# A change to a kernel

A Trainium2 kernel in Tile for eight cores. Each change is traced through the code before it is run; then its result is given, and at the end why.

## The inputs

From the reference program:

~~~python
kernel_name = 'mk_recurrent_d2_jaxref_r8_f7e1cc'
~~~

The reference program's inputs, by name, type and shape, before any split over the cores:

~~~text
L0_attn_x: bfloat16 [4, 256, 256]
L0_attn_Wq: bfloat16 [256, 256]
L0_attn_Wk: bfloat16 [256, 256]
L0_attn_Wv: bfloat16 [256, 256]
L0_attn_Wo: bfloat16 [256, 256]
L0_ffn_router_weight: bfloat16 [16, 256]
L0_ffn_router_bias: bfloat16 [16]
L0_ffn_gate_up_proj: bfloat16 [16, 256, 512]
L0_ffn_gate_up_proj_bias: bfloat16 [16, 512]
L0_ffn_down_proj: bfloat16 [16, 256, 256]
L0_ffn_down_proj_bias: bfloat16 [16, 256]
L1_attn_Wqk: bfloat16 [256, 256]
L1_attn_bqk: bfloat16 [256]
L1_attn_Wv: bfloat16 [256, 256]
L1_attn_bv: bfloat16 [256]
L1_attn_Wu: bfloat16 [256, 256]
L1_attn_bu: bfloat16 [256]
L1_attn_Wo: bfloat16 [256, 256]
L1_attn_bo: bfloat16 [256]
L1_attn_ln_g: bfloat16 [256]
L1_attn_ln_b: bfloat16 [256]
L1_ffn_router_w: bfloat16 [256, 32]
L1_ffn_w_gate: bfloat16 [32, 256, 96]
L1_ffn_w_up: bfloat16 [32, 256, 96]
L1_ffn_w_down: bfloat16 [32, 96, 256]
L1_ffn_ws_gate: bfloat16 [256, 512]
L1_ffn_ws_up: bfloat16 [256, 512]
L1_ffn_ws_down: bfloat16 [512, 256]
~~~

## The kernel

This version passes the check below. Parts that the changes do not touch are left out, as marked.

~~~python
import numpy as np
import ml_dtypes
from concourse import mybir
import concourse.bass as bass
AF = mybir.ActivationFunctionType
AL = mybir.AluOpType
AX = mybir.AxisListType
ET = mybir.EngineType
BF = mybir.dt.bfloat16
F16 = mybir.dt.float16
F32 = mybir.dt.float32
NEG = -1.0e30
# ... lines 13 to 20 left out
def _tables():
    bf = ml_dtypes.bfloat16
    ident = np.eye(128)
    blk = (np.arange(128)[:, None] // 16 == np.arange(128)[None, :] // 16)
    t16 = np.concatenate([ident, blk], 1).astype(np.float16)
    swap = np.zeros((128, 128))
    e = np.arange(128)
    swap[(e // 16) * 16 + (e % 16 + 8) % 16, e] = 1.0
    ip = np.concatenate([ident, swap], 1).astype(bf)
# ... lines 30 to 42 stand in the diff
        q = 2 * np.arange(64) + p
        m = np.where(key[None, 0:128] <= q[:, None], 0.0, NEG)
        msk[p, 0:64, 0:128] = m
        msk[p, 64:128, 0:128] = m
        msk[p, :, 128:192] = m.T
        for k in range(8):
            sele[p, 8 * p + k, k, :] = 1.0
    sel16 = np.zeros((16, 16, 128))
    for j in range(16):
        sel16[j, j, :] = -1.0
    return t16, ip, csf, msk.astype(bf), sele, sel16.astype(bf)
def kernel(tc, ins, outs):
    nc = tc.nc
    V, S, G, T, SP = nc.vector, nc.scalar, nc.gpsimd, nc.tensor, nc.sync
    t16_n, ip_n, csf_n, msk_n, sele_n, sel16_n = _tables()
    t16_d = nc.inline_tensor(t16_n, name="t16")
    ip_d = nc.inline_tensor(ip_n, name="ip")
    csf_d = nc.inline_tensor(csf_n, name="csf")
    msk_d = nc.inline_tensor(msk_n, name="msk")
    sele_d = nc.inline_tensor(sele_n, name="sele")
    sel16_d = nc.inline_tensor(sel16_n, name="sel16")
    pid = nc.partition_id()
    par = pid % 2
    rap = (pid + 1) % 2
    pair = (pid // 2) * 2
    mate = pair + rap
    with (
        tc.sbuf_pool(name="sb", bufs=1) as sb,
        tc.sbuf_pool(name="wk", bufs=3) as wk,
        tc.psum_pool(name="ps", bufs=1) as pp,
    ):
# ... lines 74 to 82 stand in the diff
            return sb.tile(shape, dt, name=name)
        oth_all = st([128, 8, 256], BF, "oth_all")
# ... lines 85 to 131 stand in the diff
        xo = st([128, 256], BF, "xo")
        SP.dma_start(out=xo[:], in_=ins["L0_attn_x"][0, bass.ds(par, 128, step=2), :])
        wqk1 = wsq("L1_attn_Wqk")
        wvu1 = st([128, 2, 512], BF, "wvu1")
        SP.dma_start(out=wvu1[:, :, 0:256], in_=ins["L1_attn_Wv"][:, :].rearrange("(c p) d -> p c d", p=128))
        SP.dma_start(out=wvu1[:, :, 256:512], in_=ins["L1_attn_Wu"][:, :].rearrange("(c p) d -> p c d", p=128))
        brow = st([1, 1024], BF, "brow")
        for i, n in enumerate(["L1_attn_bqk", "L1_attn_bv", "L1_attn_bu", "L1_attn_bo"]):
            SP.dma_start(out=brow[:, 256 * i:256 * i + 256], in_=ins[n][:].unsqueeze(0))
        wr1 = st([128, 2, 32], BF, "wr1")
        SP.dma_start(out=wr1[:], in_=ins["L1_ffn_router_w"][:, :].rearrange("(c p) d -> p c d", p=128))
        wg1 = st([128, 16, 4, 96], BF, "wg1")
        wu1 = st([128, 16, 4, 96], BF, "wu1")
        wd1 = st([128, 24, 256], BF, "wd1")
        wgr = ins["L1_ffn_w_gate"][:, :, :].rearrange("(k u) (p c) i -> (u p) k (c i)", u=2, c=4)
        wur = ins["L1_ffn_w_up"][:, :, :].rearrange("(k u) (p c) i -> (u p) k (c i)", u=2, c=4)
        wdr = ins["L1_ffn_w_down"][:, :, :].rearrange("e i h -> (e i) h").rearrange("(f p) h -> p f h", p=128)
        wsg = st([128, 2, 512], BF, "wsg")
# ... lines 150 to 169 stand in the diff
        G.memset(wrm[:], 0.0)
        onesb = st([1, 128], BF, "onesb")
        G.memset(onesb[:], 1.0)
        vv = st([128, 2, 16, 17], F16, "vv")
        G.memset(vv[:, :, :, 16:17], 1.0)
# ... lines 175 to 177 left out
        ):
            sems = list(cc.sems)
            AG = dict(repeat="R p f -> S p R f")
            def xchg(i, out, in_):
                inc = cc.remote_dma_broadcast_einops(out, in_, remote_sem=sems[i], **AG)
# ... lines 183 to 213 stand in the diff
                                op0=AL.subtract, op1=AL.mult)
            pt = pM(F16)
            ptv = pt[:, 0:512].rearrange("p (c k) -> p c k", c=2)
            for t in range(2):
                for c in range(2):
# ... lines 219 to 235 stand in the diff
                    V.max(out=t8[:, t], in_=lg[:, t])
                nm = st([128, nt], F32, name + "nm")
                V.tensor_scalar(out=nm[:], in0=t8[:, :, 0], scalar1=-1.0, scalar2=None, op0=AL.mult)
                ex = st([128, nt, n], F32, name + "ex")
                for t in range(nt):
                    S.activation(out=ex[:, t], in_=lg[:, t], func=AF.Exp, bias=nm[:, t:t + 1])
                return t8, ex
            def router_b(lg, t8, ex, n, nt, name):
                me = st([128, nt, n], F32, name + "me")
                sm = st([128, nt], F32, name + "sm")
                for t in range(nt):
                    V.scalar_tensor_tensor(out=me[:, t], in0=lg[:, t], scalar=t8[:, t, 3:4], in1=ex[:, t], op0=AL.is_ge,
                                           op1=AL.mult, accum_out=sm[:, t:t + 1])
                rc = st([128, nt], F32, name + "rc")
                V.reciprocal(rc[:], sm[:])
                o = st([128, nt, n], F16, name + "o")
                for t in range(nt):
                    V.tensor_scalar(out=o[:, t], in0=me[:, t], scalar1=rc[:, t:t + 1], scalar2=None, op0=AL.mult)
                return o
            lg = pM()
            lgv = lg[:, 0:32].rearrange("p (t e) -> p t e", t=2)
            for t in range(2):
# ... lines 258 to 315 stand in the diff
                    for f in range(2):
                        for c in range(2):
                            T.matmul(dst[:, 256 * f:256 * f + 256],
# ... lines 319 to 329 stand in the diff
                    if on_act:
# ... lines 331 to 336 stand in the diff
                V.tensor_scalar(out=gm[:], in0=gl[:], scalar1=float(SILU_CAP), scalar2=None, op0=AL.min)
                h = wk.tile([128, 512], F16, name="h")
                V.tensor_tensor(out=h[:], in0=u2[:], in1=gm[:], op=AL.mult)
                hs = st([128, 2, 256], F16, f"hs{e}")
                (G if pool_mul else V).tensor_tensor(out=hs[:], in0=h[:].rearrange("p (f t) -> p f t", f=2),
                                                     in1=scb[:, e:e + 1].broadcast_to([128, 2, 256]), op=AL.mult)
                hss[e] = hs
            def moe_down(e):
                for o in (1, 0):
# ... lines 346 to 475 stand in the diff
            px = pM(F16)
            for c in range(2):
                T.transpose(px[:, 128 * c:128 * c + 128], xn1[:, 128 * c:128 * c + 128], id16)
            mine1 = st([128, 2, 128], F16, "mine1")
            V.tensor_copy(mine1[:].rearrange("p c q -> p (c q)"), px[:, 0:256])
            px4 = pM(F16)
            xn4 = xn1[:].rearrange("t (p c) -> t c p", c=4)
            for c in range(4):
# ... lines 484 to 499 stand in the diff
            eq = st([128, 256], F32, "eq")
            S.activation(out=eq[:], in_=pq[:, 0:256], func=AF.Exp)
            t81, ex1 = router_a(lg1v, 32, 1, "r1")
            eq2 = st([128, 256], F32, "eq2")
            V.tensor_scalar(out=eq2[:], in0=eq[:], scalar1=1.0, scalar2=-1.0, op0=AL.min, op1=AL.add)
            qk = st([128, 256], BF, "qk")
            V.scalar_tensor_tensor(out=qk[:], in0=pq[:, 0:256], scalar=0.0, in1=eq2[:], op0=AL.max, op1=AL.add)
            cmb = router_b(lg1v, t81, ex1, 32, 1, "r1")[:, 0]
            hw = st([128, 32, 96], BF, "hw")
            hT = st([128, 24, 128], BF, "hT")
            z1 = pZ()
            def m1_gu(q):
                t = {}
                for w, nm in ((wg1, "g"), (wu1, "u")):
                    a, b = pM(), pM()
                    for c in range(4):
                        for u, dst in ((0, a), (1, b)):
                            T.matmul(dst[:, 0:384].rearrange("p (k i) -> p k i", i=96), x4[64 * u:64 * u + 64, c],
                                     w[64 * u:64 * u + 64, 4 * q:4 * q + 4, c], start=(c == 0), stop=(c == 3))
# ... lines 519 to 582 stand in the diff
                             start=(i == 0), stop=(i == 1))
            gu_ = st([128, 256], BF, "gu_")
            V.tensor_tensor(out=gu_[:], in0=vu[:, 256:512], in1=lng[:], op=AL.mult)
# ... lines 586 to 611 stand in the diff
            V.tensor_tensor(out=y1[:], in0=g1[:], in1=ps1[:, 0:256], op=AL.mult)
            ob = st([128, 256], BF, "ob")
            V.tensor_tensor(out=ob[:], in0=y1[:], in1=x1[:], op=AL.add)
# ... lines 615 to 617 left out
            SP.dma_start(out=ov[:, 0:2], in_=fv[:, 0:2])
            S.dma_start(out=ov[:, 2:4], in_=fv[:, 2:4])
~~~

## The check

Each version is built for the chip and then run in the instruction-level simulator with its race detector on. The run must end, and the outputs must be finite and agree with the reference within bounds. A version can fail by a data race, a semaphore race, a deadlock, NaN or inf, wrong values, a read of memory that it has not written, or a refusal by the build. The simulator fills memory that was never written with NaN and refuses most reads of bytes that still belong to an earlier tile. Tile gives a tile its slot at its first write; tiles of one tag take their slots in the order in which the code first writes them, while other ready work may be reordered; a deadlock over slots is found when the kernel is built.

## Change 1, to the kernel above

~~~diff
--- before.py
+++ after.py
@@ -30,13 +30,13 @@
     i = np.arange(128) % 8
     sign = np.where((np.arange(128) % 16) // 8 == 0, -1.0, 1.0)
     inv = 1.0 / 10000.0 ** (i / 8.0)
-    colm = (np.arange(128)[:, None] // 16 == np.arange(8)[None, :]).astype(np.float64)
-    csf = np.zeros((128, 520), np.float32)
-    key = np.array([128 * s + 2 * k + u for s in range(2) for u in range(2) for k in range(64)])
+    colm = (np.arange(128)[:, None] // 16 % 2 == np.arange(2)[None, :]).astype(np.float64)
+    csf = np.zeros((128, 514), np.float32)
+    key = np.arange(256)
     ang = inv[:, None] * key[None, :]
     csf[:, 0:256] = np.cos(ang)
     csf[:, 256:512] = np.sin(ang) * sign[:, None]
-    csf[:, 512:520] = colm
+    csf[:, 512:514] = colm
     msk = np.zeros((2, 128, 192))
     sele = np.zeros((2, 16, 8, 128), np.float16)
     for p in range(2):
@@ -74,9 +74,7 @@
         def ps(tag, bufs, dt):
             return pp.tile([128, 512 if dt == F32 else 1024], dt, tag=tag, bufs=bufs, name="p" + tag)
         def pM(dt=F32):
-            return ps("M", 4, dt)
-        def pT(dt=F32):
-            return ps("T", 3, dt)
+            return ps("M", 7, dt)
         def pZ(dt=F32):
             return ps("Z", 1, dt)
         def st(shape, dt, name):
@@ -85,47 +83,50 @@
         kv_all = st([128, 8, 256], BF, "kv_all")
         fin = st([128, 8, 256], BF, "fin")
         xt = st([128, 2, 256], BF, "xt")
-        xr = ins["L0_attn_x"][0].rearrange("(s i o) d -> o i s d", s=2, o=2)
-        SP.dma_start(out=xt[0:64], in_=xr[0])
-        S.dma_start(out=xt[64:128], in_=xr[1])
+        SP.dma_start(out=xt[:], in_=ins["L0_attn_x"][0].rearrange("(s p) d -> p s d", p=128))
         ip = st([128, 256], BF, "ip")
-        SP.dma_start(out=ip[:], in_=ip_d[:, :])
+        S.dma_start(out=ip[:], in_=ip_d[:, :])
         idb = ip[:, 0:128]
-        t16 = st([128, 256], F16, "t16")
-        S.dma_start(out=t16[:], in_=t16_d[:, :])
-        id16 = t16[:, 0:128]
-        blk = t16[:, 128:256]
         def wsq(name, eng=SP):
             t = st([128, 2, 256], BF, "w_" + name)
             eng.dma_start(out=t[:], in_=ins[name][:, :].rearrange("(c p) d -> p c d", p=128))
             return t
         wk_ = wsq("L0_attn_Wk")
+        t16 = st([128, 256], F16, "t16")
+        S.dma_start(out=t16[:], in_=t16_d[:, :])
+        id16 = t16[:, 0:128]
+        blk = t16[:, 128:256]
         wq_ = wsq("L0_attn_Wq")
         wr = st([16, 256], BF, "wr")
-        SP.dma_start(out=wr[:], in_=ins["L0_ffn_router_weight"][:, :])
+        S.dma_start(out=wr[:], in_=ins["L0_ffn_router_weight"][:, :])
+        gub = st([8, 512], BF, "gub")
+        S.dma_start(out=gub[:], in_=ins["L0_ffn_gate_up_proj_bias"][:, :])
         rb = st([1, 16], BF, "rb")
         SP.dma_start(out=rb[:], in_=ins["L0_ffn_router_bias"][:].unsqueeze(0))
-        csf = st([128, 520], F32, "csf")
-        SP.dma_start(out=csf[:], in_=csf_d[:, :])
-        gub = st([128, 8, 2, 2], BF, "gub")
-        gubr = ins["L0_ffn_gate_up_proj_bias"][:, :].rearrange("e (f p g) -> p e f g", p=128, g=2)
-        for f in range(2):
-            SP.dma_start(out=gub[:, :, f], in_=gubr[:, :, f])
         wgu = st([128, 8, 2, 512], BF, "wgu")
         wd = st([128, 8, 2, 256], BF, "wd")
-        def ld_e(e):
+        def ld_g(e):
             SP.dma_start(out=wgu[:, e], in_=ins["L0_ffn_gate_up_proj"][e].rearrange("(c p) f -> p c f", p=128))
+        def ld_d(e):
             SP.dma_start(out=wd[:, e], in_=ins["L0_ffn_down_proj"][e].rearrange("(f p) h -> p f h", p=128))
-        ld_e(0)
+        csf = st([128, 514], F32, "csf")
+        SP.dma_start(out=csf[:], in_=csf_d[:, :])
+        ld_g(0)
         wv_ = wsq("L0_attn_Wv")
         sele = st([16, 8, 128], F16, "sele")
         SP.dma_start(out=sele[:], in_=sele_d[bass.ds(par, 1), :, :, :].rearrange("a p e f -> p (a e) f"))
+        ld_g(1)
         msk = st([128, 192], BF, "msk")
         SP.dma_start(out=msk[:], in_=msk_d[bass.ds(par, 1), :, :].rearrange("a p f -> p (a f)"))
         sel16 = st([16, 16, 128], BF, "sel16")
         SP.dma_start(out=sel16[:], in_=sel16_d[:, :, :])
-        for e in range(1, 8):
-            ld_e(e)
+        ld_d(0)
+        ld_g(2)
+        ld_d(1)
+        for e in range(3, 8):
+            ld_g(e)
+            ld_d(e - 1)
+        ld_d(7)
         wo_ = wsq("L0_attn_Wo")
         db = st([16, 256], BF, "db")
         SP.dma_start(out=db[:], in_=ins["L0_ffn_down_proj_bias"][:, :])
@@ -150,20 +151,14 @@
         wsu = st([128, 2, 512], BF, "wsu")
         lng = st([128, 256], BF, "lng")
         lnb = st([128, 256], BF, "lnb")
-        for q in range(4):
+        def ld_q(q):
             ks = slice(4 * q, 4 * q + 4)
             SP.dma_start(out=wg1[:, ks].rearrange("p k c i -> p k (c i)"), in_=wgr[:, ks])
             SP.dma_start(out=wu1[:, ks].rearrange("p k c i -> p k (c i)"), in_=wur[:, ks])
-            if q == 0:
-                SP.dma_start(out=lng[:], in_=ins["L1_attn_ln_g"][:].unsqueeze(0).broadcast_to([128, 256]))
-                SP.dma_start(out=lnb[:], in_=ins["L1_attn_ln_b"][:].unsqueeze(0).broadcast_to([128, 256]))
             SP.dma_start(out=wd1[:, 6 * q:6 * q + 6], in_=wdr[:, 6 * q:6 * q + 6])
-            if q == 1:
-                SP.dma_start(out=wsg[:], in_=ins["L1_ffn_ws_gate"][:, :].rearrange("(c p) d -> p c d", p=128))
-                SP.dma_start(out=wsu[:], in_=ins["L1_ffn_ws_up"][:, :].rearrange("(c p) d -> p c d", p=128))
-        wo1 = wsq("L1_attn_Wo")
-        wsd = st([128, 4, 256], BF, "wsd")
-        SP.dma_start(out=wsd[:], in_=ins["L1_ffn_ws_down"][:, :].rearrange("(c p) d -> p c d", p=128))
+        ld_q(0)
+        SP.dma_start(out=wsg[:], in_=ins["L1_ffn_ws_gate"][:, :].rearrange("(c p) d -> p c d", p=128))
+        SP.dma_start(out=wsu[:], in_=ins["L1_ffn_ws_up"][:, :].rearrange("(c p) d -> p c d", p=128))
         nhalf = st([128, 2], F32, "nhalf")
         G.memset(nhalf[:], -0.5)
         wrm = st([128, 512], BF, "wrm")
@@ -183,31 +178,42 @@
                 cc.wait_inc(sems[i], inc, acquire=[out])
             dum = st([128, 1], F32, "dum")
             S.activation(out=dum[:], in_=nhalf[:, 0:1], func=AF.Exp)
-            wz = pM()
-            for _ in range(10):
-                T.matmul(wz[:], wrm[:, 0:128], wrm[:], start=True, stop=True)
+            def warm(n, w=512):
+                p_ = pM()
+                for _ in range(n):
+                    T.matmul(p_[:, 0:w], wrm[:, 0:128], wrm[:, 0:w], start=True, stop=True)
+            warm(7)
             def ln_stats(src, n, name):
                 stt_ = st([128, n, 6], F32, name + "s")
                 mv = st([128, n, 2], F32, name + "mv")
-                ve = st([128, n], F32, name + "ve")
                 rs = st([128, n], F32, name + "rs")
                 for t in range(n):
                     V.bn_stats(out=stt_[:, t], in_=src(t))
                 for t in range(n):
                     V.bn_aggr(out=mv[:, t], in_=stt_[:, t])
+                ve = st([128, n], F32, name + "ve")
                 V.tensor_scalar(out=ve[:], in0=mv[:, :, 1], scalar1=1e-5, scalar2=None, op0=AL.add)
                 G.tensor_tensor(out=rs[:], in0=ve[:], in1=nhalf[:, 0:n], op=AL.pow)
                 return mv, rs
             mv, rs = ln_stats(lambda t: xt[:, t], 2, "ln0")
-            def wT2(w, name, eng):
+            def wT2(w, name):
                 t = st([128, 2, 2, 2, 128], BF, name)
                 for c in range(2):
-                    p_ = pT()
+                    p_ = pM()
                     for e in range(2):
                         T.matmul(p_[:, 256 * e:256 * e + 256], w[:, e, 128 * c:128 * c + 128], ip[:], start=True, stop=True)
                     S.copy(t[:, c].rearrange("p a b k -> p (a b k)"), p_[:])
                 return t
-            wkT = wT2(wk_, "wkT", S)
+            wkT = wT2(wk_, "wkT")
+            wqT = wT2(wq_, "wqT")
+            pw = pM(BF)
+            for c in range(2):
+                T.transpose(pw[:, 16 * c:16 * c + 16], wr[:, 128 * c:128 * c + 128], idb[0:16, 0:16])
+            gubv = gub[:].rearrange("e (f k g) -> e f k g", f=2, g=2)
+            for f in range(2):
+                for g in range(2):
+                    T.transpose(pw[:, 32 + 16 * f + 8 * g:40 + 16 * f + 8 * g], gubv[:, f, :, g], idb[0:8, 0:8])
+            pgb = pw[:, 32:64].rearrange("p (f g e) -> p e f g", f=2, g=2)
             xn = st([128, 2, 256], F16, "xn")
             for t in range(2):
                 V.tensor_scalar(out=xn[:, t], in0=xt[:, t], scalar1=mv[:, t, 0:1], scalar2=rs[:, t:t + 1],
@@ -219,17 +225,16 @@
                     T.transpose(ptv[:, c, 128 * t:128 * t + 128], xn[:, t, 128 * c:128 * c + 128], id16)
             xT = st([128, 2, 256], F16, "xT")
             xnT = st([128, 2, 256], F16, "xnT")
-            S.copy(xnT[:], ptv)
-            pto = pt[:, 0:512].rearrange("p (c s u i) -> p c s u i", c=2, s=2, u=2)
+            pto = ptv.rearrange("p c (i u) -> p c i u", u=2)
             for o in range(2):
-                V.tensor_copy(xT[:, :, 128 * o:128 * o + 128].rearrange("p c (s i) -> p c s i", s=2).unsqueeze(3),
-                              pto[:, :, :, bass.ds(par if o == 0 else rap, 1), :])
-            pw = pT(BF)
-            for c in range(2):
-                T.transpose(pw[:, 16 * c:16 * c + 16], wr[:, 128 * c:128 * c + 128], idb[0:16, 0:16])
+                V.tensor_copy(xT[:, :, 128 * o:128 * o + 128].unsqueeze(3), pto[:, :, :, bass.ds(par if o == 0 else rap, 1)])
             wrT = st([128, 2, 16], BF, "wrT")
             S.copy(wrT[:], pw[:, 0:32].rearrange("p (c e) -> p c e", c=2))
-            wqT = wT2(wq_, "wqT", S)
+            S.copy(xnT[:], ptv)
+            gbs = st([128, 8, 2], F32, "gbs")
+            V.tensor_scalar(out=gbs[:], in0=pgb[:, :, :, 0], scalar1=1.702, scalar2=None, op0=AL.mult)
+            ub = st([128, 8, 2], F32, "ub")
+            V.tensor_scalar(out=ub[:], in0=pgb[:, :, :, 1], scalar1=1.0, scalar2=None, op0=AL.add)
             def router_a(lg, n, nt, name):
                 t8 = st([128, nt, 8], F32, name + "t8")
                 for t in range(nt):
@@ -258,58 +263,9 @@
                 for c in range(2):
                     T.matmul(lgv[:, t], xT[:, c, 128 * t:128 * t + 128], wrT[:, c], start=(c == 0), stop=False)
                 T.matmul(lgv[:, t], onesb[:], rb[:], start=False, stop=True)
-            cos, sin, colm = csf[:, 0:256], csf[:, 256:512], csf[:, 512:520]
-            def proj(w, v, rhs, n, dst):
-                for m in range(2):
-                    for c in range(2):
-                        T.matmul(dst[:, m], w[:, c, m, v], rhs(c), start=(c == 0), stop=(c == 1))
-            ka, kb = pT(), pT()
-            kav = ka[:].rearrange("p (m k) -> p m k", m=2)
-            kbv = kb[:].rearrange("p (m k) -> p m k", m=2)
-            proj(wkT, 0, lambda c: xnT[:, c], 256, kav)
-            proj(wkT, 1, lambda c: xnT[:, c], 256, kbv)
-            t8, ex = router_a(lgv, 16, 2, "r0")
-            kt1 = st([128, 2, 256], F32, "kt1")
-            kt2 = st([128, 2, 256], F32, "kt2")
-            V.tensor_tensor(out=kt1[:], in0=kav, in1=cos.unsqueeze(1).broadcast_to([128, 2, 256]), op=AL.mult)
-            V.tensor_tensor(out=kt2[:], in0=kbv, in1=sin.unsqueeze(1).broadcast_to([128, 2, 256]), op=AL.mult)
-            kT = st([128, 2, 256], F16, "kT")
-            G.tensor_tensor(out=kT[:], in0=kt1[:], in1=kt2[:], op=AL.add)
-            sc = router_b(lgv, t8, ex, 16, 2, "r0")
-            qab = pT()
-            qav = qab[:].rearrange("p (v m k) -> p v m k", v=2, m=2)
-            for v in range(2):
-                proj(wqT, v, lambda c: xT[:, c, 0:128], 128, qav[:, v])
-            cso = csf[:, 0:512].rearrange("p (v s o i) -> p v s o i", v=2, s=2, o=2)
-            qt = st([128, 2, 2, 128], F32, "qt")
-            for m in range(2):
-                V.tensor_tensor(out=qt[:, :, m].rearrange("p v (s i) -> p v s i", s=2).unsqueeze(3),
-                                in0=qav[:, :, m].rearrange("p v (s i) -> p v s i", s=2).unsqueeze(3),
-                                in1=cso[:, :, :, bass.ds(par, 1), :], op=AL.mult)
-            qT = st([128, 2, 128], F16, "qT")
-            V.tensor_tensor(out=qT[:], in0=qt[:, 0], in1=qt[:, 1], op=AL.add)
-            gbs = st([128, 8, 2], F32, "gbs")
-            V.tensor_scalar(out=gbs[:], in0=gub[:, :, :, 0], scalar1=1.702, scalar2=None, op0=AL.mult)
-            ub = st([128, 8, 2], F32, "ub")
-            V.tensor_scalar(out=ub[:], in0=gub[:, :, :, 1], scalar1=1.0, scalar2=None, op0=AL.add)
-            pst = pM(F16)
-            for t in range(2):
-                T.transpose(pst[0:16, 128 * t:128 * t + 128], sc[:, t], id16)
-            scT = st([16, 256], F16, "scT")
-            V.tensor_copy(scT[:], pst[0:16, 0:256])
-            scTo = scT[:, 0:128]
-            scb = st([128, 8, 256], F16, "scb")
-            def score_bc(k):
-                p_ = pT()
-                for i in range(2):
-                    T.matmul(p_[:, 256 * i:256 * i + 256], sele[:, 2 * k + i], scT[:], start=True, stop=True)
-                S.activation(out=scb[:, 2 * k:2 * k + 2].rearrange("p e t -> p (e t)"), in_=p_[:], func=AF.Copy, scale=1.0 / 1.702)
-            qbd = st([128, 2, 2, 8, 64], F16, "qbd")
-            def qbd_j(j):
-                V.tensor_scalar(out=qbd[:, :, :, j, :], in0=qT[:].rearrange("p c (s q) -> p s c q", s=2),
-                                scalar1=colm[:, j:j + 1], scalar2=None, op0=AL.mult)
             zz = pZ()
             hss = {}
+            scb = st([128, 8, 256], F16, "scb")
             def moe_gu(e):
                 pg, pu = pM(), pM()
                 for dst, gu in ((pg, 0), (pu, 1)):
@@ -319,11 +275,13 @@
                                      wgu[:, e, c, 256 * f:256 * f + 256].rearrange("p (k g) -> p k g", g=2)[:, :, gu],
                                      xT[:, c], start=(c == 0), stop=(c == 1))
                 return pg, pu
-            def moe_el(e, pg, pu, on_act, pool_mul):
+            def moe_g(e, pg):
                 gl = wk.tile([128, 512], F16, name="gl")
                 for f in range(2):
                     S.activation(out=gl[:, 256 * f:256 * f + 256], in_=pg[:, 256 * f:256 * f + 256], func=AF.Silu,
                                  scale=1.702, bias=gbs[:, e, f:f + 1])
+                return gl
+            def moe_u(e, pu, on_act):
                 u1 = wk.tile([128, 512], F16, name="u1")
                 for f in range(2):
                     fs = slice(256 * f, 256 * f + 256)
@@ -331,6 +289,8 @@
                         S.activation(out=u1[:, fs], in_=pu[:, fs], func=AF.Identity, bias=ub[:, e, f:f + 1])
                     else:
                         V.tensor_scalar(out=u1[:, fs], in0=pu[:, fs], scalar1=ub[:, e, f:f + 1], scalar2=8.0, op0=AL.add, op1=AL.min)
+                return u1
+            def moe_h(e, gl, u1, pool_mul):
                 u2 = wk.tile([128, 512], F16, name="u2")
                 V.tensor_scalar(out=u2[:], in0=u1[:], scalar1=8.0, scalar2=-6.0, op0=AL.min, op1=AL.max)
                 gm = wk.tile([128, 512], F16, name="gm")
@@ -346,130 +306,186 @@
                     for f in range(2):
                         T.matmul(zz[:, 256 * o:256 * o + 256], hss[e][:, f, 128 * o:128 * o + 128], wd[:, e, f],
                                  start=(e == 0 and o == 1 and f == 0), stop=(e == 7 and o == 0 and f == 1))
+            cos, sin, colm = csf[:, 0:256], csf[:, 256:512], csf[:, 512:514]
+            def proj(w, v, rhs, n, dst):
+                for m in range(2):
+                    for c in range(2):
+                        T.matmul(dst[:, m], w[:, c, m, v], rhs(c), start=(c == 0), stop=(c == 1))
+            t8, ex = router_a(lgv, 16, 2, "r0")
+            ka, kb = pM(), pM()
+            kav = ka[:].rearrange("p (m k) -> p m k", m=2)
+            kbv = kb[:].rearrange("p (m k) -> p m k", m=2)
+            proj(wkT, 0, lambda c: xnT[:, c], 256, kav)
+            proj(wkT, 1, lambda c: xnT[:, c], 256, kbv)
+            gu0 = moe_gu(0)
+            qab = pM()
+            qav = qab[:].rearrange("p (v m k) -> p v m k", v=2, m=2)
+            for v in range(2):
+                proj(wqT, v, lambda c: xT[:, c, 0:128], 128, qav[:, v])
+            kt1 = st([128, 2, 256], F32, "kt1")
+            kt2 = st([128, 2, 256], F32, "kt2")
+            V.tensor_tensor(out=kt1[:], in0=kav, in1=cos.unsqueeze(1).broadcast_to([128, 2, 256]), op=AL.mult)
+            sc = router_b(lgv, t8, ex, 16, 2, "r0")
+            V.tensor_tensor(out=kt2[:], in0=kbv, in1=sin.unsqueeze(1).broadcast_to([128, 2, 256]), op=AL.mult)
+            kT = st([128, 2, 256], F16, "kT")
+            G.tensor_tensor(out=kT[:], in0=kt1[:], in1=kt2[:], op=AL.add)
+            cso = csf[:, 0:512].rearrange("p (v i u) -> p v i u", v=2, u=2)
+            qt = st([128, 2, 2, 128], F32, "qt")
+            for m in range(2):
+                V.tensor_tensor(out=qt[:, :, m].unsqueeze(3), in0=qav[:, :, m].unsqueeze(3),
+                                in1=cso[:, :, :, bass.ds(par, 1)], op=AL.mult)
+            u_0 = moe_u(0, gu0[1], True)
+            g_0 = moe_g(0, gu0[0])
+            pst = pM(F16)
+            for t in range(2):
+                T.transpose(pst[0:16, 128 * t:128 * t + 128], sc[:, t], id16)
+            scT = st([16, 256], F16, "scT")
+            V.tensor_copy(scT[:], pst[0:16, 0:256])
+            qT = st([128, 2, 128], F16, "qT")
+            V.tensor_tensor(out=qT[:], in0=qt[:, 0], in1=qt[:, 1], op=AL.add)
+            def score_bc(k):
+                p_ = pM()
+                for i in range(2):
+                    T.matmul(p_[:, 256 * i:256 * i + 256], sele[:, 2 * k + i], scT[:], start=True, stop=True)
+                S.activation(out=scb[:, 2 * k:2 * k + 2].rearrange("p e t -> p (e t)"), in_=p_[:], func=AF.Copy, scale=1.0 / 1.702)
+            qbd = st([128, 2, 2, 2, 64], F16, "qbd")
+            for j in range(2):
+                V.tensor_scalar(out=qbd[:, :, :, j, :], in0=qT[:].rearrange("p c (s q) -> p s c q", s=2),
+                                scalar1=colm[:, j:j + 1], scalar2=None, op0=AL.mult)
             mx = st([128, 16], BF, "mx")
             M0 = msk[:, 0:128].unsqueeze(1)
             MT = msk[:, 128:192].unsqueeze(1)
-            def s0_max(c):
-                p_ = pT()
-                for j2 in range(4):
-                    T.matmul(p_[:, 128 * j2:128 * j2 + 128], qbd[:, 0, c, 2 * j2:2 * j2 + 2, :], kT[:, c, 0:128], start=(j2 == 0), stop=False)
-                T.matmul(p_[:], idb, M0.broadcast_to([128, 4, 128]), start=False, stop=True)
-                V.tensor_reduce(out=mx[:, 4 * c:4 * c + 4], in_=p_[:].rearrange("p (j k) -> p j k", k=128), axis=AX.X, op=AL.max)
-            def s1_max(c, b):
-                p_ = pT()
-                for i in range(2):
-                    j2 = 2 * b + i
-                    T.matmul(p_[:, 256 * i:256 * i + 256], qbd[:, 1, c, 2 * j2:2 * j2 + 2, :], kT[:, c, :], start=(i == 0), stop=False)
-                pv = p_[:].rearrange("p (j k) -> p j k", k=256)
-                T.matmul(pv[:, :, 128:256], idb, M0.broadcast_to([128, 2, 128]), start=False, stop=True)
-                V.tensor_reduce(out=mx[:, 8 + 4 * c + 2 * b:10 + 4 * c + 2 * b], in_=pv, axis=AX.X, op=AL.max)
+            def s_max(slot):
+                nk = 128 * (slot + 1)
+                ts = [pM() for _ in range(4)]
+                for c in range(2):
+                    for g in range(4):
+                        rows = slice(32 * g, 32 * g + 32)
+                        T.matmul(ts[g][:, nk * c:nk * c + nk], qbd[rows, slot, c].rearrange("p h q -> p (h q)"), kT[rows, c, 0:nk],
+                                 start=(c == 0), stop=False)
+                for g in range(4):
+                    v = ts[g][:, 0:2 * nk].rearrange("p (c k) -> p c k", c=2)
+                    T.matmul(v[:, :, nk - 128:nk], idb, M0.broadcast_to([128, 2, 128]), start=False, stop=True)
+                    V.tensor_reduce(out=mx[:, 8 * slot + 2 * g:8 * slot + 2 * g + 2], in_=v, axis=AX.X, op=AL.max)
             pts = {}
-            def st_exp(s_, kt, c):
-                a = pT()
-                T.matmul(a[:], kT[:, c, 128 * kt:128 * kt + 128], qbd[:, s_, c], start=True, stop=False)
-                if kt == s_:
-                    T.matmul(a[:], idb, MT.broadcast_to([128, 8, 64]), start=False, stop=False)
-                for j2 in range(4):
-                    T.matmul(a[:, 128 * j2:128 * j2 + 128], sel16[:, 8 * s_ + 4 * c + j2], mT[:], start=False, stop=(j2 == 3))
-                e_ = st([128, 8, 64], F16, f"pt{s_}{kt}{c}")
-                S.activation(out=e_[:].rearrange("p h q -> p (h q)"), in_=a[:], func=AF.Exp, scale=0.25)
-                pts[s_, kt, c] = e_
-            gu = {}
-            gu[0] = moe_gu(0)
-            score_bc(0)
-            pv_ = pT()
-            wvp = pT()
-            wvT = st([128, 2, 256], BF, "wvT")
+            def st_exp(slot):
+                nt = slot + 1
+                ts = [pM() for _ in range(4)]
+                vs = [t[:, 0:256 * nt].rearrange("p (t c k) -> p t c k", t=nt, c=2) for t in ts]
+                for kt in range(nt):
+                    for c in range(2):
+                        for g in range(4):
+                            rows = slice(32 * g, 32 * g + 32)
+                            T.matmul(vs[g][:, kt, c], kT[rows, c, 128 * kt:128 * kt + 128],
+                                     qbd[rows, slot, c].rearrange("p h q -> p (h q)"), start=(kt == 0 and c == 0), stop=False)
+                for g in range(4):
+                    T.matmul(vs[g][:, slot].rearrange("p c (h q) -> p (c h) q", q=64), idb, MT.broadcast_to([128, 4, 64]),
+                             start=False, stop=False)
+                    for c in range(2):
+                        T.matmul(vs[g][:, :, c], sel16[:, 8 * slot + 2 * g + c],
+                                 mT[:].unsqueeze(1).broadcast_to([16, nt, 128]), start=False, stop=(c == 1))
+                    e_ = st([128, nt, 2, 2, 64], F16, f"pt{slot}{g}")
+                    S.activation(out=e_[:].rearrange("p t c h q -> p (t c h q)"), in_=ts[g][:, 0:256 * nt], func=AF.Exp, scale=0.25)
+                    pts[slot, g] = e_
+            wvp = pM()
             for c in range(2):
                 for e in range(2):
                     T.matmul(wvp[:, 256 * c + 128 * e:256 * c + 128 * e + 128], wv_[:, e, 128 * c:128 * c + 128], idb, start=True, stop=True)
+            wvT = st([128, 2, 256], BF, "wvT")
             S.copy(wvT[:].rearrange("p c e -> p (c e)"), wvp[:])
-            for j in range(8):
-                qbd_j(j)
-            score_bc(1)
-            moe_el(0, *gu[0], True, True)
+            score_bc(0)
+            gu1 = moe_gu(1)
+            moe_h(0, g_0, u_0, True)
+            u_1 = moe_u(1, gu1[1], True)
+            g_1 = moe_g(1, gu1[0])
+            pv_ = pM()
             for t in range(2):
                 for c in range(2):
                     T.matmul(pv_[:, 256 * t:256 * t + 256], xnT[:, c, 128 * t:128 * t + 128], wvT[:, c], start=(c == 0), stop=(c == 1))
             S.copy(vv[:, :, :, 0:16], pv_[:].rearrange("p (t h d) -> p t h d", t=2, h=16))
-            gu[1] = moe_gu(1)
-            s0_max(0)
-            s0_max(1)
-            moe_el(1, *gu[1], True, True)
-            gu[2] = moe_gu(2)
+            s_max(0)
+            moe_h(1, g_1, u_1, True)
+            gu2 = moe_gu(2)
+            u_ = moe_u(2, gu2[1], True)
+            g_ = moe_g(2, gu2[0])
+            score_bc(1)
+            moe_h(2, g_, u_, True)
+            moe_down(0)
+            s_max(1)
+            gu3 = moe_gu(3)
+            moe_down(1)
+            u_ = moe_u(3, gu3[1], True)
+            g_ = moe_g(3, gu3[0])
             score_bc(2)
-            s1_max(0, 0)
-            s1_max(0, 1)
-            moe_down(0)
-            moe_el(2, *gu[2], True, True)
-            gu[3] = moe_gu(3)
-            score_bc(3)
-            s1_max(1, 0)
-            s1_max(1, 1)
-            moe_down(1)
-            moe_el(3, *gu[3], True, True)
-            pm = pT(BF)
+            moe_h(3, g_, u_, True)
+            pm = pM(BF)
             T.transpose(pm[0:16, 0:128], mx[:], idb)
             mT = st([16, 128], BF, "mT")
             V.tensor_copy(mT[:], pm[0:16, 0:128])
-            for e in range(4, 8):
-                gu[e] = moe_gu(e)
-                moe_down(e - 2)
-                moe_el(e, *gu[e], e < 5, e < 7)
-            T.matmul(zz[:, 0:256], scTo, db[:], start=False, stop=False)
-            wop = pT()
-            woT = st([128, 2, 256], BF, "woT")
+            wop = pM()
             for c in range(2):
                 for e in range(2):
                     T.matmul(wop[:, 256 * c + 128 * e:256 * c + 128 * e + 128], wo_[:, e, 128 * c:128 * c + 128], idb, start=True, stop=True)
-            S.copy(woT[:].rearrange("p c e -> p (c e)"), wop[:])
-            st_exp(0, 0, 0)
-            st_exp(0, 0, 1)
+            woT = st([128, 2, 256], BF, "woT")
+            for e in range(4, 8):
+                gu = moe_gu(e)
+                moe_down(e - 2)
+                if e == 4:
+                    score_bc(3)
+                    S.copy(woT[:].rearrange("p c e -> p (c e)"), wop[:])
+                u_ = moe_u(e, gu[1], e < 6)
+                g_ = moe_g(e, gu[0])
+                moe_h(e, g_, u_, e < 7)
+            T.matmul(zz[:, 0:256], scT[:, 0:128], db[:], start=False, stop=False)
+            st_exp(0)
             moe_down(6)
             moe_down(7)
             oth = st([128, 256], BF, "oth")
             V.tensor_copy(oth[:], zz[:, 256:512])
             xchg(0, oth_all[:], oth[:])
-            st_exp(1, 0, 0)
-            st_exp(1, 0, 1)
-            st_exp(1, 1, 0)
-            st_exp(1, 1, 1)
+            st_exp(1)
             av = pM()
-            for s_, kt in ((0, 0), (1, 0), (1, 1)):
-                for h in range(16):
-                    T.matmul(av[64 * s_:64 * s_ + 64, 17 * h:17 * h + 17], pts[s_, kt, h // 8][:, h % 8], vv[:, kt, h],
-                             start=(kt == 0 and h == 0), stop=(kt == s_ and h == 15))
+            for s_ in range(2):
+                for kt in range(s_ + 1):
+                    for h in range(16):
+                        c, g, h2 = h // 8, h % 8 // 2, h % 2
+                        T.matmul(av[64 * s_:64 * s_ + 64, 17 * h:17 * h + 17], pts[s_, g][:, kt, c, h2], vv[:, kt, h],
+                                 start=(kt == 0 and h == 0), stop=(kt == s_ and h == 15))
             avv = av[:, 0:272].rearrange("p (h d) -> p h d", d=17)
             rcp = st([128, 16], F32, "rcp")
             V.reciprocal(rcp[:], avv[:, :, 16])
             on = st([128, 16, 16], F16, "on")
             V.tensor_tensor(out=on[:], in0=avv[:, :, 0:16], in1=rcp[:].unsqueeze(2).broadcast_to([128, 16, 16]), op=AL.mult)
             onf = on[:].rearrange("p h d -> p (h d)")
-            def transp2(src, dt, ident, name, eng):
-                p_ = pM(dt)
-                for c in range(2):
-                    T.transpose(p_[:, 128 * c:128 * c + 128], src[:, 128 * c:128 * c + 128], ident)
-                t = st([128, 2, 128], dt, name)
-                if eng is S:
-                    S.copy(t[:].rearrange("p c q -> p (c q)"), p_[:, 0:256])
-                else:
-                    eng.tensor_copy(t[:].rearrange("p c q -> p (c q)"), p_[:, 0:256])
-                return t
-            oT = transp2(onf, F16, id16, "oT", V)
+            warm(3)
+            poT = pM(F16)
+            for c in range(2):
+                T.transpose(poT[:, 128 * c:128 * c + 128], onf[:, 128 * c:128 * c + 128], id16)
+            oT = st([128, 2, 128], F16, "oT")
+            V.tensor_copy(oT[:].rearrange("p c q -> p (c q)"), poT[:, 0:256])
+            warm(2)
+            sps = pM()
+            for c in range(2):
+                T.matmul(sps[:, 0:256], oT[:, c], woT[:, c], start=(c == 0), stop=(c == 1))
+            warm(12)
             zs = st([128, 1, 256], F32, "zs")
             V.tensor_tensor(out=zs[:], in0=zz[:, 0:256].unsqueeze(1), in1=oth_all[:, bass.ds(mate, 1), :], op=AL.add)
-            sps = pM()
-            for c in range(2):
-                T.matmul(sps[:, 0:256], oT[:, c], woT[:, c], start=(c == 0), stop=(c == 1))
-            z = zs[:, 0]
+            V.memset(wg1[:, 8, 0, 0:1], 0.0)
             th = st([128, 256], F32, "th")
-            S.activation(out=th[:], in_=z, func=AF.Tanh, scale=0.5)
-            gz = st([128, 256], F32, "gz")
-            V.scalar_tensor_tensor(out=gz[:], in0=th[:], scalar=1.0, in1=z, op0=AL.add, op1=AL.mult)
+            S.activation(out=th[:], in_=zs[:, 0], func=AF.Tanh, scale=0.5)
+            w_ = st([128, 256], F32, "w_")
+            V.tensor_tensor(out=w_[:], in0=zs[:, 0], in1=sps[:, 0:256], op=AL.mult)
             y = st([128, 256], F32, "y")
-            V.tensor_tensor(out=y[:], in0=gz[:], in1=sps[:, 0:256], op=AL.mult)
+            V.scalar_tensor_tensor(out=y[:], in0=th[:], scalar=1.0, in1=w_[:], op0=AL.add, op1=AL.mult)
             x1 = st([128, 256], F32, "x1")
             V.scalar_tensor_tensor(out=x1[:], in0=y[:], scalar=0.5, in1=xo[:], op0=AL.mult, op1=AL.add)
+            ld_q(2)
+            SP.dma_start(out=lng[:], in_=ins["L1_attn_ln_g"][:].unsqueeze(0).broadcast_to([128, 256]))
+            SP.dma_start(out=lnb[:], in_=ins["L1_attn_ln_b"][:].unsqueeze(0).broadcast_to([128, 256]))
+            wo1 = wsq("L1_attn_Wo")
+            wsd = st([128, 4, 256], BF, "wsd")
+            SP.dma_start(out=wsd[:], in_=ins["L1_ffn_ws_down"][:, :].rearrange("(c p) d -> p c d", p=128))
+            ld_q(3)
             mv1, rs1 = ln_stats(lambda t: x1[:], 1, "ln1")
             xn1 = st([128, 256], F16, "xn1")
             V.tensor_scalar(out=xn1[:], in0=x1[:], scalar1=mv1[:, 0, 0:1], scalar2=rs1[:, 0:1], op0=AL.subtract, op1=AL.mult)
@@ -484,16 +500,16 @@
                 for u in range(2):
                     T.transpose(px4[64 * u:64 * u + 64, 128 * c:128 * c + 128], xn4[:, c, :], id16)
             x4 = st([128, 4, 128], F16, "x4")
-            S.copy(x4[:].rearrange("p c q -> p (c q)"), px4[:, 0:512])
-            lg1 = pT()
+            V.tensor_copy(x4[:].rearrange("p c q -> p (c q)"), px4[:, 0:512])
+            pq = pM()
+            for c in range(2):
+                T.matmul(pq[:, 0:256], mine1[:, c], wqk1[:, c], start=(c == 0), stop=False)
+            T.matmul(pq[:, 0:256], onesb[:], brow[:, 0:256], start=False, stop=True)
+            lg1 = pM()
             for c in range(2):
                 T.matmul(lg1[:, 0:32], mine1[:, c], wr1[:, c], start=(c == 0), stop=(c == 1))
             lg1v = lg1[:, 0:32].unsqueeze(1)
-            pq = pT()
-            for c in range(2):
-                T.matmul(pq[:, 0:256], mine1[:, c], wqk1[:, c], start=(c == 0), stop=False)
-            T.matmul(pq[:, 0:256], onesb[:], brow[:, 0:256], start=False, stop=True)
-            pvu = pT()
+            pvu = pM()
             for c in range(2):
                 T.matmul(pvu[:], mine1[:, c], wvu1[:, c], start=(c == 0), stop=False)
             T.matmul(pvu[:], onesb[:], brow[:, 256:768], start=False, stop=True)
@@ -519,64 +535,65 @@
                     t[nm] = (a, b)
                 return t
             def m1_el(q, t, pool):
+                sg_ = []
                 for u in range(2):
                     sgl = wk.tile([128, 384], BF, name="sgl", bufs=4)
                     S.activation(out=sgl[:], in_=t["g"][u][:, 0:384], func=AF.Silu)
+                    sg_.append(sgl)
+                for u in range(2):
                     h_ = wk.tile([128, 384], BF, name="h_", bufs=4)
-                    V.tensor_tensor(out=h_[:], in0=sgl[:], in1=t["u"][u][:, 0:384], op=AL.mult)
+                    V.tensor_tensor(out=h_[:], in0=sg_[u][:], in1=t["u"][u][:, 0:384], op=AL.mult)
                     es = slice(8 * q + u, 8 * q + 8, 2)
                     (G if pool else V).tensor_tensor(out=hw[:, es], in0=h_[:].rearrange("p (k i) -> p k i", i=96),
                                                      in1=cmb[:, es].unsqueeze(2).broadcast_to([128, 4, 96]), op=AL.mult)
-            def m1_tr(q, eng):
-                p_ = pT(BF)
-                hwf = hw[:].rearrange("p e i -> p (e i)")
-                for i in range(6):
-                    T.transpose(p_[:, 128 * i:128 * i + 128], hwf[:, 768 * q + 128 * i:768 * q + 128 * i + 128], idb)
-                dst = hT[:, 6 * q:6 * q + 6].rearrange("p f t -> p (f t)")
+            hwf = hw[:].rearrange("p e i -> p (e i)")
+            def m1_tr(f0, n, eng):
+                p_ = pM(BF)
+                for i in range(n):
+                    T.transpose(p_[:, 128 * i:128 * i + 128], hwf[:, 128 * (f0 + i):128 * (f0 + i) + 128], idb)
+                dst = hT[:, f0:f0 + n].rearrange("p f t -> p (f t)")
                 if eng is S:
-                    S.copy(dst, p_[:, 0:768])
+                    S.copy(dst, p_[:, 0:128 * n])
                 else:
-                    V.tensor_copy(dst, p_[:, 0:768])
-            def m1_down(q):
-                for i in range(6):
-                    T.matmul(z1[:, 0:256], hT[:, 6 * q + i], wd1[:, 6 * q + i], start=(q == 0 and i == 0), stop=(q == 3 and i == 5))
-            t_ = m1_gu(0)
+                    V.tensor_copy(dst, p_[:, 0:128 * n])
+            def m1_down(f0, n):
+                for f in range(f0, f0 + n):
+                    T.matmul(z1[:, 0:256], hT[:, f], wd1[:, f], start=(f == 0), stop=(f == 23))
+            g0 = m1_gu(0)
             vu = st([128, 512], BF, "vu")
             S.activation(out=vu[:], in_=pvu[:], func=AF.Silu)
-            m1_el(0, t_, True)
-            pkv = pT()
+            m1_el(0, g0, True)
+            pkv = pM()
             for c in range(2):
                 T.matmul(pkv[:, 128 * c:128 * c + 128], qk[:, 128 * c:128 * c + 128], vu[:, 128 * c:128 * c + 128], start=True, stop=True)
             kvm = st([128, 2, 128], BF, "kvm")
             V.tensor_tensor(out=kvm[:], in0=pkv[:, 0:256].rearrange("p (c k) -> p c k", c=2),
                             in1=blk.unsqueeze(1).broadcast_to([128, 2, 128]), op=AL.mult)
             xchg(1, kv_all[:], kvm[:].rearrange("p c q -> p (c q)"))
-            t_ = m1_gu(1)
-            sg, su = pT(), pT()
+            g1_ = m1_gu(1)
+            m1_el(1, g1_, True)
+            sg, su = pM(), pM()
             for dst, w in ((sg, wsg), (su, wsu)):
                 for f in range(4):
                     for c in range(2):
                         T.matmul(dst[:, 128 * f:128 * f + 128], w[:, c, 128 * f:128 * f + 128], mine1[:, c], start=(c == 0), stop=(c == 1))
-            m1_el(1, t_, True)
-            m1_tr(0, S)
-            m1_down(0)
-            t_ = m1_gu(2)
             sgs = st([128, 512], F32, "sgs")
             S.activation(out=sgs[:], in_=sg[:], func=AF.Silu)
             hsh = st([128, 4, 128], BF, "hsh")
             V.tensor_tensor(out=hsh[:].rearrange("p f q -> p (f q)"), in0=sgs[:], in1=su[:], op=AL.mult)
-            for f in range(4):
-                T.matmul(z1[:, 0:256], hsh[:, f], wsd[:, f], start=False, stop=False)
-            pq1 = pT(BF)
+            m1_tr(0, 6, S)
+            pq1 = pM(BF)
             for c in range(2):
                 T.transpose(pq1[:, 128 * c:128 * c + 128], qk[:, 128 * c:128 * c + 128], idb)
             qT1 = st([128, 2, 128], BF, "qT1")
             V.tensor_copy(qT1[:].rearrange("p c q -> p (c q)"), pq1[:, 0:256])
-            m1_el(2, t_, True)
-            m1_tr(1, S)
-            m1_down(1)
-            t_ = m1_gu(3)
-            po = pT()
+            g2_ = m1_gu(2)
+            m1_down(0, 6)
+            m1_el(2, g2_, True)
+            for f in range(4):
+                T.matmul(z1[:, 0:256], hsh[:, f], wsd[:, f], start=False, stop=False)
+            m1_tr(6, 6, S)
+            po = pM()
             for c in range(2):
                 for i in range(2):
                     T.matmul(po[:, 128 * c:128 * c + 128], qT1[:, c], kv_all[:, bass.ds(pair + i, 1), 128 * c:128 * c + 128],
@@ -586,26 +603,29 @@
             bu_ = st([128, 256], BF, "bu_")
             V.tensor_tensor(out=bu_[:], in0=vu[:, 256:512], in1=lnb[:], op=AL.mult)
             mvo, rso = ln_stats(lambda t: po[:, 0:256], 1, "lno")
-            m1_el(3, t_, False)
+            g3_ = m1_gu(3)
+            m1_down(6, 6)
             on1 = st([128, 256], BF, "on1")
             V.tensor_scalar(out=on1[:], in0=po[:, 0:256], scalar1=mvo[:, 0, 0:1], scalar2=rso[:, 0:1], op0=AL.subtract, op1=AL.mult)
             o1a = st([128, 256], BF, "o1a")
             V.tensor_tensor(out=o1a[:], in0=on1[:], in1=gu_[:], op=AL.mult)
             o1 = st([128, 256], BF, "o1")
             V.tensor_tensor(out=o1[:], in0=o1a[:], in1=bu_[:], op=AL.add)
-            m1_tr(2, S)
-            m1_tr(3, V)
-            m1_down(2)
-            m1_down(3)
+            m1_el(3, g3_, False)
+            m1_tr(12, 6, S)
             po1 = pM(BF)
             for c in range(2):
                 T.transpose(po1[:, 128 * c:128 * c + 128], o1[:, 128 * c:128 * c + 128], idb)
             o1T = st([128, 2, 128], BF, "o1T")
-            V.tensor_copy(o1T[:].rearrange("p c q -> p (c q)"), po1[:, 0:256])
+            S.copy(o1T[:].rearrange("p c q -> p (c q)"), po1[:, 0:256])
+            m1_down(12, 6)
+            m1_tr(18, 3, V)
+            m1_tr(21, 3, S)
             ps1 = pM()
             for c in range(2):
                 T.matmul(ps1[:, 0:256], o1T[:, c], wo1[:, c], start=(c == 0), stop=False)
             T.matmul(ps1[:, 0:256], onesb[:], brow[:, 768:1024], start=False, stop=True)
+            m1_down(18, 6)
             g1 = st([128, 256], F32, "g1")
             S.activation(out=g1[:], in_=z1[:, 0:256], func=AF.Silu)
             y1 = st([128, 256], F32, "y1")
~~~

### Trace

1. Hunks in order.
- Tables: `colm` becomes [128,2], `csf` 514 wide, `key` natural order.
- Pools: tag T (3 banks) removed, tag M goes from 4 to 7 bufs, Z stays 1.
- Loads: `xt` natural, `gub` [8,512], `ld_e` split into `ld_g`/`ld_d`.
- L1 loads: the `for q in range(4)` loop becomes `def ld_q(q)` plus calls; `lng`, `lnb`, `wo1`, `wsd` move later.
- Front: `warm`, `wT2` on M, `gub` transposed through `pw`, `xT` picked by parity.
- L0 MoE: `moe_el` split into `moe_g`, `moe_u`, `moe_h`.
- Attention: `qbd` [128,2,2,2,64], `s_max` and `st_exp` on 32-row groups, `pts` keyed by (slot, g).
- Middle: a V memset into `wg1`, then `ld_q(2)` and `ld_q(3)`.
- L1: order of `pq`/`lg1`, `m1_el` split, `m1_tr`/`m1_down` take (f0, n).

2. Tables and token order. `xt` row p of slab s is token 128s+p, so `ptv` holds tokens 0..255 in order. `pto` splits them as (i u), and `bass.ds(par...)` picks token 2i+par for i = 0..127. `xo` reads rows `bass.ds(par, 128, step=2)`, the same order. `cso` splits the angle columns the same way, and the mask uses q = 2i+p against keys 0..127. Shapes agree: `qt[:, :, m].unsqueeze(3)` is [128,2,128,1], as is its `cso` slice. Closed by `key = np.arange(256)`.

3. PSUM space: `pM` 7 plus `pZ` 1 is 8 banks, all that a partition has.
Could M deadlock? The live set in code order is what matters. Before `gu0`: `lg` (read again in `router_b`), `ka`, `kb`; then `pg`, `pu`, `qab` make 6, and `kt1`, `router_b`, `kt2`, `qt`, `u_0`, `g_0` read all of them before `pst`. `s_max` opens 4 with earlier ones read out. `st_exp` opens 4. `sps` lives across `warm(12)`, which opens one. In L1, `pvu` plus four of `m1_gu(0)` is 5; `po` plus four of `m1_gu(3)` is 5. No first write needs an eighth slot, so it closes.

4. Bias path. `gubv[:, f, :, g]` is [8,128]; its transpose lands in 8 columns at 32+16f+8g: 32, 40, 48, 56. That fills 32..63, which `pgb` views as (f g e). `pw` columns 0..31 belong to `wr`. Every bf16 run is even in length and starts on a 4-byte boundary, as the Trainium skill's PSUM page requires for 2-byte transposes. `gbs` and `ub` are written before `moe_g`/`moe_u` in code order. Closes.

5. Row groups. Feature row p of chunk c is head 8c+p//16, and rows 32g..32g+31 hold heads 8c+2g and 8c+2g+1; `colm` splits them by p//16%2. `s_max(0)`: nk = 128, four tiles, c = 0 starts the bank and c = 1 writes columns 128..255 with bits clear, so it overwrites. The mask then adds over v[:, :, 0:128]. `s_max(1)`: nk = 256, columns 0..511, mask on keys 128..255 only.
Do different row tiles collide in one bank? The skill's PSUM page says that two TensorE writes from different row tiles of one tiling mode into one bank × quadrant raise a collision. Each g has its own tile `ts[g]`, hence its own bank. The later `idb` matmul spans all 128 rows, and the 16-row `sel16` matmul to the same bank follows that full-height one. No two different 32-row tiles run side by side in one bank, so the suspicion closes.

6. Max index. `mx` column 8·slot+2g+c holds rows (h q); after the transpose `mT` row 8·slot+2g+c goes to `sel16[:, 8 * slot + 2 * g + c]`, added to `vs[g][:, :, c]`. For slot 1, g = 3, c = 1 the index is 15, the last. The AV loop at h = 15 takes c = 1, g = 3, h2 = 1, and `vv[:, kt, 15]`. Matches.

7. `V.memset(wg1[:, 8, 0, 0:1], 0.0)`: one element per partition in block k = 8. `ld_q(2)` covers ks = 8..11 afterwards, so the DMA overwrites it and Tile orders the write after write. The first reader of block 8 is `m1_gu(2)`, later in the code. Closed by `ld_q(2)` on a following line.

8. Who writes the rest of `wg1`, `wu1`, `wd1`? The old loop ran q = 0, 1, 2, 3. The new function writes `wg1[:, 4q:4q+4]`, `wu1` alike, `wd1[:, 6q:6q+6]`. Calls in the diff: `ld_q(0)` before `wsg`, `ld_q(2)` after `x1`, `ld_q(3)` after `wsd`.
Is there an `ld_q(1)`? The hunk that defines `ld_q` declares 14 new lines, and the 14 printed ones contain only `ld_q(0)`. The remaining hunks contain only the calls with 2 and 3. Lines left out are unchanged, and the old kernel has no `ld_q` (the function is introduced by this diff), so none can call it.
The written blocks are therefore k = 0..3 and 8..15 of the gate and up weights, and f = 0..5 and 12..23 of the down weights. Blocks k = 4..7 (experts 8..15) and f = 6..11 have no writer.

9. Are those blocks read? `g1_ = m1_gu(1)` has q = 1 and uses `w[64 * u:64 * u + 64, 4 * q:4 * q + 4, c]`, that is k = 4..7 of both weights. First trip: c = 0, u = 0, rows 0..63, 4 × 96 columns into a. `m1_down(6, 6)` reads `wd1[:, 6]` through `wd1[:, 11]`. Both calls run unconditionally on every core.
Could an older write cover those bytes? `wg1`, `wu1` and `wd1` come from `st` in a bufs=1 pool under their own names, and the only other write is the memset at k = 8. The bytes hold the simulator's NaN fill. Routing zeros would not hide it: `hw` multiplies `h_` by `cmb`, and NaN times zero stays NaN.

10. Remaining places. `m1_down` starts at f = 0 and stops at 23; the `hsh` matmuls fall between with `start=False`. `m1_tr(18, 3)` and `m1_tr(21, 3)` fill `hT` 18..23 before `m1_down(18, 6)`. `w_` times (th+1) then 0.5 equals the former product. `xchg` and its semaphores are unchanged. Nothing else opens.

11. Weighing. The one fault found is certain on every schedule: the quarter q = 1 of the L1 expert weights is never loaded and `m1_gu(1)` reads it. The root is a read of never-written memory; if the simulator only lets the fill through, NaN in the matmul result is its symptom. Since no build-time fault or race appears earlier, the forecast is a failure at that read.

Verdict before the run: it reads memory that it has not written, or goes out of bounds (chance of passing: 3 in 100).

### Result

The version failed with a data race.

~~~text
concourse.bass_interp.WorkerRaceCondition: Worker process crashed during simulation: 1 (exit code 1), 2 (exit code 1), 3 (exit code 1), 4 (exit code 1), 5 (exit code 1), 6 (exit code 1), 7 (exit code 1), 8 (exit code 1)
Worker 1 raised bass_rust.PsumBankConflict: PSUM bank conflict (core 0): PE WRITE(pM_627) and the earlier PE WRITE(pM_627) both use PSUM bank 4, partitions 0-31, and nothing orders them: the earlier instruction is PE instruction #378 and engine PE is only synchronized with PE instructions through #324. PSUM collision: two Tensor Engine matmuls from different row tiles (stationary operands at SBUF partitions 32 and 0, tiling mode 32x128) write the same PSUM bank quadrant (partitions 0-127 and 0-127) without ordering. The PE array runs different row tiles of one tiling mode concurrently; on trn2 [cut]
Prior Instruction I-635 :  PE Matmult out=[dt.float32@pM_627_set+128:[[512, 128], [1, 128]]] in=[dt.float16@qbd_341_set+16512:[[512, 32], [1, 128]], dt.float16@kT_323_set+16640:[[512, 32], [1, 128]]] start_tensor_calc=False stop_tensor_calc=False tile_size=(32, 128) tile_position=(32, 0) ldweights=False  layer=timed_kernel
Current Instruction I-644 :  PE Matmult out=[dt.float32@pM_627_set:[[512, 128], [1, 128]]] in=[dt.bfloat16@mT_500_set:[[128, 16], [1, 128]], dt.bfloat16@sel16_141_set+256:[[2048, 16], [1, 128]]] start_tensor_calc=False stop_tensor_calc=False tile_size=(32, 128) tile_position=(0, 0) ldweights=False  layer=timed_kernel
Prior Instruction Traceback:
File "kernel.py", line 440, in kernel
st_exp(0)
File "kernel.py", line 379, in st_exp
T.matmul(vs[g][:, kt, c], kT[rows, c, 128 * kt:128 * kt + 128],
~~~

## Trying a fix

The message, cut near its end, names two PE writes to tile pM_627, bank 4. The prior I-635 is `st_exp(0)`'s `kT[rows, c, ...]` matmul with g = 1, c = 1: stationary rows start at 32, tile (32, 128). The current I-644 is the new `sel16` matmul: 16 rows at 0, padded to the same mode. Step 5 trusted the `idb` matmul between them, but queue order does not order different row tiles of one tiling mode. The 32-row `rows` split set it off; g = 2, 3 and `st_exp(1)` share it. The subtraction must leave that mode. Zero-padding `sel16` and `mT` to 128 rows does so like the `idb` matmul, without four shifted copies of `mT`. Separately, step 8's missing `ld_q(1)` would show next, so it is added.

~~~diff
--- before.py
+++ after.py
@@ -48,5 +48,5 @@
         for k in range(8):
             sele[p, 8 * p + k, k, :] = 1.0
-    sel16 = np.zeros((16, 16, 128))
+    sel16 = np.zeros((128, 16, 128))
     for j in range(16):
         sel16[j, j, :] = -1.0
@@ -119,5 +119,5 @@
         msk = st([128, 192], BF, "msk")
         SP.dma_start(out=msk[:], in_=msk_d[bass.ds(par, 1), :, :].rearrange("a p f -> p (a f)"))
-        sel16 = st([16, 16, 128], BF, "sel16")
+        sel16 = st([128, 16, 128], BF, "sel16")
         SP.dma_start(out=sel16[:], in_=sel16_d[:, :, :])
         ld_d(0)
@@ -158,4 +158,5 @@
             SP.dma_start(out=wd1[:, 6 * q:6 * q + 6], in_=wdr[:, 6 * q:6 * q + 6])
         ld_q(0)
+        ld_q(1)
         SP.dma_start(out=wsg[:], in_=ins["L1_ffn_ws_gate"][:, :].rearrange("(c p) d -> p c d", p=128))
         SP.dma_start(out=wsu[:], in_=ins["L1_ffn_ws_up"][:, :].rearrange("(c p) d -> p c d", p=128))
@@ -384,5 +385,5 @@
                     for c in range(2):
                         T.matmul(vs[g][:, :, c], sel16[:, 8 * slot + 2 * g + c],
-                                 mT[:].unsqueeze(1).broadcast_to([16, nt, 128]), start=False, stop=(c == 1))
+                                 mT[:].unsqueeze(1).broadcast_to([128, nt, 128]), start=False, stop=(c == 1))
                     e_ = st([128, nt, 2, 2, 64], F16, f"pt{slot}{g}")
                     S.activation(out=e_[:].rearrange("p t c h q -> p (t c h q)"), in_=ts[g][:, 0:256 * nt], func=AF.Exp, scale=0.25)
@@ -421,6 +422,7 @@
             pm = pM(BF)
             T.transpose(pm[0:16, 0:128], mx[:], idb)
-            mT = st([16, 128], BF, "mT")
-            V.tensor_copy(mT[:], pm[0:16, 0:128])
+            mT = st([128, 128], BF, "mT")
+            V.memset(mT[:], 0.0)
+            V.tensor_copy(mT[0:16, :], pm[0:16, 0:128])
             wop = pM()
             for c in range(2):
~~~

Each `ts[g]` bank then receives one 32-row tile followed only by full-height matmuls, the mix that `s_max` already ran with `idb`. Rows 16..127 add zero times zero, so values stay. Both tiles keep their bytes per partition, since a shorter tile reserves them anyway, and no PSUM slot is added. `ld_q(1)` fills blocks 4..7 and `wd1` 6..11 before `m1_gu(1)`. The remaining risk is a further fault in the L1 part that the early stop hid. Chance of passing: 84 in 100.

The patched version passed the check.

The patched version passed, so the row-tile conflict and the missing load are both gone in the simulator; it was not run on a chip. The patch cures: the subtraction no longer uses a row tile, and the score split stays. It gives up the 16-row form and enlarges the `sel16` table eightfold. "The subtraction must leave that mode" is too strong: rows of `sel16` and `mT` starting at 32g would share the scores' row tile. No run tested `ld_q(1)` alone.

## Why change 1 failed

The rule, in the message and on the Trainium skill's PSUM page, is that different row tiles may not write one PSUM bank at the same time, and software must keep them apart. Disjoint columns do not help, and the full-height `idb` matmul between the two did not count as ordering for the detector.

In the kernel before change 1, the scores used all 128 rows of `kT` and `qbd`, so the 16-row `sel16` matmul was the one row tile in its bank.

The page measures error 1004 for overlapping row tiles at 4 or more columns. Here a full-height matmul stands between them, and nothing shown tests whether it prevents the overlap. Harm on a chip is therefore unclear.

The trace in hindsight. Step 5 is where it went wrong. It raised exactly this question and closed it with "the 16-row `sel16` matmul to the same bank follows that full-height one. No two different 32-row tiles run side by side in one bank". That assumed queue order past a full-height matmul is an ordering. The PSUM page it cited leaves synchronization of different row tiles to software. Comparing `rows = slice(32 * g, 32 * g + 32)` with the start partition 0 of `sel16` at g = 1 would have shown two row tiles in one bank.

Step 11's "no build-time fault or race appears earlier" falls with it: `st_exp(0)` stands before `m1_gu(1)`.

Steps 8 and 9 found a genuine second fault, not reached in this run. The patched version does not have it, since it adds `ld_q(1)`. How it would have been reported was not run. In step 8, 14 is the length of the hunk's new side; only four of those lines are added.

To carry over. When a change splits matmuls into row tiles, list for each PSUM bank the start partition of every matmul with fewer than 128 rows that writes it, small helper operands included. Two different row tiles of one tiling mode that write one bank and quadrant need a real ordering, and a full-height matmul between them did not count as one here.
